# A change to a kernel

A Trainium2 kernel in raw Bass. Each change is traced through the code before it is run; then its result is given, and at the end why.

## The inputs

From the reference program:

~~~python
kernel_name = 'mk_sandwich_d1_jaxref_r4_c83c6a'
~~~

The reference program's inputs, by name, type and shape:

~~~text
L0_attn_x: float32 [1, 4096, 512]
L0_attn_A_log: float32 [512, 16]
L0_attn_D_skip: float32 [512]
L0_attn_W_x: float32 [512, 96]
L0_attn_W_dt: float32 [64, 512]
L0_attn_b_dt: float32 [512]
L0_ffn_gate_w: float32 [512, 8]
L0_ffn_w1: float32 [8, 512, 2048]
L0_ffn_b1: float32 [8, 2048]
L0_ffn_w2: float32 [8, 2048, 512]
L0_ffn_b2: float32 [8, 512]
L0_ffn_wd: float32 [8, 512, 32]
L0_ffn_wu: float32 [8, 32, 512]
L0_ffn_sw1: float32 [512, 2048]
L0_ffn_sb1: float32 [2048]
L0_ffn_sw2: float32 [2048, 512]
L0_ffn_sb2: float32 [512]
L0_ffn_swd: float32 [512, 32]
L0_ffn_swu: float32 [32, 512]
~~~

## The kernel

This version passes the check below. Parts that the changes do not touch are left out, as marked.

~~~python
from contextlib import ExitStack
import concourse.bass as bass
from concourse import mybir
F32 = mybir.dt.float32
F32R = mybir.dt.float32r
I32 = mybir.dt.int32
ALU = mybir.AluOpType
ACT = mybir.ActivationFunctionType
AXX = mybir.AxisListType.X
P = 128
T, D = 4096, 512
NS, RANK = 16, 64
DT = D // P
CH = 512
CT = CH // P
NCH = T // CH
NT = T // P
E, K = 8, 2
CAP = int(T * 1.25 / E)
SLOTS = K * CAP
FF, LR = 4 * D, 32
FC = FF // P
EPS = 1e-5
TG, NG = 2, NS // 2
SHARE = 0.2
def after(eng, sem, value):
    if isinstance(value, int) and value <= 0:
        return
    eng.wait_ge(sem, value)
# ... lines 30 to 32 left out
def prepare(nc, sem, const, early, x, A_log, D_skip, W_x, W_dt, b_dt, dt_d, dtx_d, bc_d, xT_d):
    ident, A_neg, eps, Dg = const["ident"], const["A_neg"], const["eps"], const["Dg"]
    NX = RANK + 2 * NS
    XR = 3
    with ExitStack() as ctx:
        def sb(name, shape, dt=F32):
            return ctx.enter_context(nc.sbuf_tensor(name, shape, dt))
# ... lines 40 to 43 left out
        alog = sb("alog", [P, DT, NS])
# ... lines 45 to 69 left out
        def steps(lead, lag):
            return range(-lead, NCH + lag)
        @block.sync
        def _(sp):
# ... lines 74 to 82 left out
            def store_bc(c):
                sp.wait_ge(s_xpT, c + 1)
                sp.dma_start(bc_d[:, c * CH:(c + 1) * CH], xpT[c % 2][RANK:NX, :]).then_inc(s_obc[c % 2], 16)
            def store_dt(c):
                sp.wait_ge(s_dt, c + 1)
# ... lines 88 to 98 stand in the diff
                for s in range(2):
                    load_pass(sp, dt_d, dtx_d, early, s)
                load_skip(sp, xT_d, early, 0)
            for i in steps(2, 4):
                if 0 <= i + 2 < NCH:
                    load(i + 2)
                if 0 <= i - 1 < NCH:
                    store_xT(i - 1)
                if 0 <= i - 2 < NCH:
# ... lines 108 to 115 stand in the diff
                sp.wait_ge(s_odx[c % 2], (c // 2 + 1) * 16)
            for c in range(NCH - XR, NCH):
                sp.wait_ge(s_oxT[c % XR], (c // XR + 1) * 16)
        @block.gpsimd
        def _(pool):
# ... lines 121 to 127 left out
            for c in range(NCH):
# ... lines 129 to 131 left out
                nc.gpsimd.tensor_scalar(sd[:, :], mv[q][:, :, 1], EPS, None, ALU.add).then_inc(s_sd, 1)
                nc.gpsimd.tensor_scalar(nmr[q][:, :], mv[q][:, :, 0], -1.0, None, ALU.mult).then_inc(s_neg, 1)
# ... lines 134 to 137 left out
                nc.gpsimd.tensor_tensor(nmr[q][:, :], nmr[q][:, :], rstd[q][:, :], ALU.mult).then_inc(s_nm, 1)
        @block.scalar
        def _(act):
# ... lines 141 to 154 left out
            def norm(c):
                act.wait_ge(s_nm, c + 1)
                a, q = xn[c % XR], c % 2
                for t in range(CT):
                    nc.scalar.activation(a[:, t, :], a[:, t, :], ACT.Identity, bias=nmr[q][:, t:t + 1],
                                         scale=rstd[q][:, t:t + 1]).then_inc(s_xn, 1)
            def decay(c):
# ... lines 162 to 165 left out
                nc.scalar.activation(u[:, :, :], u[:, :, :], ACT.Exp, scale=-1.0).then_inc(s_u, 1)
# ... lines 167 to 175 left out
            for i in steps(0, 3):
                if 0 <= i - 1 < NCH:
                    evacuate(i - 1)
                if 0 <= i < NCH:
                    norm(i)
                if 0 <= i - 2 < NCH:
                    decay(i - 2)
                if 0 <= i - 1 < NCH:
                    project(i - 1)
                if 0 <= i - 2 < NCH:
                    log(i - 2)
        @block.vector
        def _(dve):
# ... lines 189 to 198 left out
            def finish(c):
# ... lines 200 to 202 left out
                v.scalar_tensor_tensor(dt[q][:, :, :], psZ[:, :, :], 0.0, lg[:, :, :], ALU.max, ALU.add).then_inc(s_r, 1)
# ... lines 204 to 209 left out
                v.tensor_tensor(dx[q][:, :, :], dt[q][:, :, :], xnT[c % XR][:, :, :], ALU.mult).then_inc(s_dx, 1)
            def one_plus(c):
                dve.wait_ge(s_u, c + 1)
                after(dve, s_lg, c)
                v.tensor_scalar(w1[:, :, :], u[:, :, :], 1.0, None, ALU.add).then_inc(s_w1, 1)
                dve.wait_ge(s_w1, c + 1)
                after(dve, s_dt, c)
                v.scalar_tensor_tensor(low[:, :, :], w1[:, :, :], -1.0, u[:, :, :], ALU.add, ALU.subtract)\
# ... lines 218 to 223 left out
            v.tensor_scalar(A_neg[:, :, :], A_neg[:, :, :], -1.0, None, ALU.mult).then_inc(s_A, 1)
            dve.wait_ge(s_ident, 1)
            dve.wait_ge(s_w, 64)
            for d in range(DT):
                v.tensor_scalar(Dg[:, d, :], ident[:, :], dsk[:, d:d + 1], None, ALU.mult).then_inc(s_Dg, 1)
            for i in steps(0, 3):
                if 0 <= i - 3 < NCH:
                    finish(i - 3)
                if 0 <= i + 1 < NCH:
                    stats(i + 1)
                if 0 <= i - 2 < NCH:
                    one_plus(i - 2)
        @block.tensor
        def _(pe):
# ... lines 238 to 262 left out
            for i in steps(0, 3):
                if 0 <= i - 1 < NCH:
                    turn(i - 1)
                if 0 <= i - 2 < NCH:
                    step_size(i - 2)
                if 0 <= i - 1 < NCH:
                    project(i - 1)
def load_table(sp, bc_d, tiles, sems, base, j, c):
    src = bc_d[base + j * TG:base + (j + 1) * TG, c * CH:(c + 1) * CH]
    sp.dma_start(tiles[j][:, :, :], src.partition_broadcast(P)).then_inc(sems[j], 16)
def load_pass(sp, dt_d, dtx_d, early, s):
    c, d, q = s // DT, s % DT, s % 2
    cols = slice(c * CH, (c + 1) * CH)
    sp.dma_start(early["dts"][q][:, :], dt_d[d, :, cols]).then_inc(early["s_ld"][q], 16)
    sp.dma_start(early["dtx"][q][:, :], dtx_d[d, :, cols]).then_inc(early["s_ld"][q], 16)
def load_skip(sp, xT_d, early, s):
    c, d = s // DT, s % DT
    sp.dma_start(early["sk"][:, :], xT_d[d, :, c * CH:(c + 1) * CH]).then_inc(early["s_sk"], 16)
NU = NS * DT
U_RING, PR_RING = 6, 5
U_LEAD = 5
J = FC + 1
BT = 4
# ... lines 286 to 288 left out
UP_AT = tuple(37 + 3 * j for j in range(J))
# ... lines 290 to 297 left out
END = (NCH + 1) * NU
# ... lines 299 to 302 left out
def mix(nc, sem, const, early, x, dt_d, dtx_d, bc_d, xT_d, w, ws_d, lgT_d, x1_d, xt_d, sh_d):
    ident, A_neg, mv1, Dg = const["ident"], const["A_neg"], const["mv_x1"], const["Dg"]
    Bt, Ct, dts, dtx, sk = (early[n] for n in ("Bt", "Ct", "dts", "dtx", "sk"))
    s_ld, s_sk, s_B, s_C = (early[n] for n in ("s_ld", "s_sk", "s_B", "s_C"))
    PASSES, UNITS = NCH * DT, NCH * NU
    with ExitStack() as ctx:
        def sb(name, shape, dt=F32):
            return ctx.enter_context(nc.sbuf_tensor(name, shape, dt))
# ... lines 311 to 329 left out
        b1T, b2bc = sb("sb1T", [P, FC]), sb("sb2bc", [P, D])
        yst = two("ysh", [P, D]) + xn
        psA = [ctx.enter_context(nc.psum_tensor(f"b_psA{q}", [P, CH], F32)) for q in range(2)]
        psY = ctx.enter_context(nc.psum_tensor("b_psY", [P, CT, P], F32))
# ... lines 334 to 338 left out
        s_ys, s_st, s_mv, s_sd, s_rs, s_nm, s_yn, s_st2, s_mv1, s_sd2, s_rs2, s_nm2 = (
            sem(f"b_{n}") for n in ("y_out", "stats", "meanvar", "var_eps", "rstd", "nmr", "normed", "stats2",
# ... lines 341 to 348 left out
        s_mm1, s_ev, s_g, s_h0a, s_h0, s_hh, s_hl, s_mm2, s_yev = (
# ... lines 350 to 372 left out
        def C_in(eng, g):
            if g % NU < NS:
                eng.wait_ge(s_C[g % NS // TG], (g // NU + 1) * 16)
        def C_of(g):
            return Ct[g % NS // TG][:, g % TG, :]
# ... lines 378 to 381 left out
        def ups_done(n):
            return n // FC * J + n % FC + 2
        @block.sync
        def _(sp):
            def next_pass(s):
                after(sp, s_yc, s - 1)
                load_pass(sp, dt_d, dtx_d, early, s)
            def next_skip(s):
                after(sp, s_yc, s)
                load_skip(sp, xT_d, early, s)
            def used(c, j):
                return (c - 1) * NU + (DT - 1) * NS + (j + 1) * TG
# ... lines 394 to 423 left out
            def store_sh(b, t):
                sp.wait_ge(s_yev, b * BT + t + 1)
                sp.dma_start(rows(sh_d, b, t), yst[t][:, :]).then_inc(s_sh[t], 16)
            def store_logits(b):
                sp.wait_ge(s_ev, b * J + 1)
# ... lines 429 to 435 left out
            sp.dma_start(b2bc[:, :], w["sb2"].partition_broadcast(P)).then_inc(s_bias, 16)
# ... lines 437 to 467 left out
            sp.wait_ge(s_out, 16 * NCH)
# ... lines 469 to 474 left out
        def _(act):
            def decay(g):
# ... lines 477 to 484 left out
                nc.scalar.activation(psA[g % 2][:, :], dts[s % 2][:, :], ACT.Exp,
                                     scale=A_neg[:, s % DT, n:n + 1]).then_inc(s_dA, 1)
            def take(s):
# ... lines 488 to 492 left out
                nc.scalar.copy(ys[c % 2][:, :, d * P:(d + 1) * P], psY[:, :, :]).then_inc(s_ys, 1)
            def norm(c, t):
                act.wait_ge(s_nm, c + 1)
                nc.scalar.activation(ys[c % 2][:, t, :], ys[c % 2][:, t, :], ACT.Identity, bias=nmr[:, t:t + 1],
                                     scale=rstd[:, t:t + 1]).then_inc(s_yn, 1)
            def norm_x1(b, t):
# ... lines 499 to 502 left out
                nc.scalar.activation(xn[t % 2][:, :], ys[b % 2][:, t, :], ACT.Identity, bias=nmr2[:, t:t + 1],
                                     scale=rstd2[:, t:t + 1]).then_inc(s_xn, 1)
# ... lines 505 to 509 left out
            def hidden_out(b, j):
                act.wait_ge(s_mm1, b * J + j + 1)
# ... lines 512 to 523 left out
            def gelus(b, q):
                act.wait_ge(s_ev, b * J + 4 * q + 5)
# ... lines 526 to 534 left out
            def h_hi(b, j):
                n = weight_index(b, j)
                act.wait_ge(s_g, b * 9 + (j - 1) // 2 + 2)
                if n >= HH_RING:
                    act.wait_ge(s_mm2, ups_done(n + 1 - HH_RING))
# ... lines 540 to 558 left out
            for g in range(END):
# ... lines 560 to 564 left out
                if g == NU:
                    act.wait_ge(s_bias, 32)
                    nc.scalar.mul(b2bc[:, :], b2bc[:, :], SHARE).then_inc(s_b02, 1)
# ... lines 568 to 592 left out
        def _(dve):
            nc.vector.memset(carry[:, :], 0.0).then_inc(s_c0, 1)
            dve.wait_ge(s_c0, 1)
            def recur(g):
# ... lines 597 to 601 left out
                nc.vector.tensor_tensor_scan(psA[q][:, :], psA[q][:, :], u[g % U_RING][:, :],
                                             carry[:, k:k + 1], ALU.mult, ALU.add).then_inc(s_h, 1)
# ... lines 604 to 634 left out
            def shared_out(b, t):
                dve.wait_ge(s_mm2, (b + 1) * J)
# ... lines 637 to 641 left out
                nc.vector.scalar_tensor_tensor(yst[t][:, :], psS[t][:, :], SHARE, b2bc[:, :], ALU.mult, ALU.add)\
                    .then_inc(s_yev, 1)
# ... lines 644 to 679 left out
        def _(pool):
            def drive(g):
                s, n = g // NS, g % NS
                if n == 0:
                    loaded(pool, s)
                if g % NU < NS:
                    pool.wait_ge(s_B[n // TG], (g // NU + 1) * 16)
                after(pool, s_h, g - U_RING + 1)
                nc.gpsimd.tensor_tensor(u[g % U_RING][:, :], dtx[s % 2][:, :], Bt[n // TG][:, n % TG, :], ALU.mult)\
# ... lines 689 to 697 left out
            def inverse(c):
                pool.wait_ge(s_mv, (c + 1) * CT)
                after(pool, s_yn, c * CT)
                nc.gpsimd.tensor_scalar(sd[:, :], mv[:, :, 1], EPS, None, ALU.add).then_inc(s_sd, 1)
                nc.gpsimd.tensor_scalar(nmr[:, :], mv[:, :, 0], -1.0, None, ALU.mult).then_inc(s_neg, 1)
# ... lines 703 to 706 left out
                nc.gpsimd.tensor_tensor(nmr[:, :], nmr[:, :], rstd[:, :], ALU.mult).then_inc(s_nm, 1)
            def residual(c, o):
                pool.wait_ge(s_yn, c * CT + o + 2)
                nc.gpsimd.dma_start(ys[c % 2][:, o:o + 2, :],
                                    x[c * CH + o * P:c * CH + (o + 2) * P, :].rearrange("(t p) d -> p t d", p=P),
                                    accum_op=ALU.add).then_inc(s_x1[o // 2], 16)
            def inverse_x1(b):
# ... lines 714 to 716 left out
                nc.gpsimd.tensor_scalar(sd2[:, :], mv1[:, rows, 1], EPS, None, ALU.add).then_inc(s_sd2, 1)
                nc.gpsimd.tensor_scalar(nmr2[:, :], mv1[:, rows, 0], -1.0, None, ALU.mult).then_inc(s_neg2, 1)
# ... lines 719 to 722 left out
                nc.gpsimd.tensor_tensor(nmr2[:, :], nmr2[:, :], rstd2[:, :], ALU.mult).then_inc(s_nm2, 1)
# ... lines 724 to 736 left out
            def load_w2(n):
# ... lines 738 to 740 left out
                if n >= W2_RING:
                    pool.wait_ge(s_mm2, ups_done(n - W2_RING))
# ... lines 743 to 777 left out
        def _(pe):
            def add(g):
                s, n = g // NS, g % NS
# ... lines 781 to 783 left out
                for t in range(CT):
                    last = nc.tensor.matmul(psY[:, t, :], pr[g % PR_RING][:, t * P:(t + 1) * P], ident[:, :],
# ... lines 786 to 788 left out
            def add_skip(s):
                pe.wait_ge(s_sk, (s + 1) * 16)
                for t in range(CT):
                    last = nc.tensor.matmul(psY[:, t, :], sk[:, t * P:(t + 1) * P], Dg[:, s % DT, :],
                                            start=False, stop=True, skip_group_check=True)
                last.then_inc(s_yc, 1)
            def turn(b, t):
                pe.wait_ge(s_xn, b * BT + t + 1)
                if t == 0:
                    after(pe, s_ev, b * J)
# ... lines 799 to 803 left out
            def up(b, j):
# ... lines 805 to 809 left out
                else:
                    n = weight_index(b, j)
                    pe.wait_ge(s_ev, b * J + j)
# ... lines 813 to 819 left out
            def down(b, j):
                if j == 0:
                    after(pe, s_yev, b * BT)
# ... lines 823 to 835 left out
                last.then_inc(s_mm2, 1)
            for g in range(END):
                if g < UNITS:
                    add(g)
                    if g % NS == NS - 1:
                        add_skip(g // NS)
                for b in blocks(g):
# ... lines 843 to 845 left out
                    for j in range(J):
# ... lines 847 to 850 left out
SB = T // (BT * P)
ST = SLOTS // P
EB = ((0, 2), (2, 4), (6, 4))
# ... lines 854 to 860 left out
Y_TILE = ((0, 1), (2, 3, 0, 1), (2, 3, 0, 1))
# ... lines 862 to 864 left out
def experts(nc, sem, const, w, ws_d, lgT_d, x1_d, xt_d, acc_d, w_d):
    ident, eps, mv1 = const["ident"], const["eps"], const["mv_x1"]
    wgt = const["wgt"]
    with ExitStack() as ctx:
        def sb(name, shape, dt=F32, where=ctx):
            return where.enter_context(nc.sbuf_tensor(name, shape, dt))
# ... lines 871 to 880 left out
        yst = [sb(f"yst{q}", [P, D]) for q in range(4)]
        b2bc = sb("b2bc", [P, D])
# ... lines 883 to 886 left out
        wsl = sb("slot_weights", [P, ST])
# ... lines 888 to 890 left out
        RB = sb("RB", [P, K, NT, E], F32, rt)
# ... lines 892 to 902 left out
        late = RB[:, 1, :, :].rearrange("p t e -> p (t e)").bitcast(I32)
        row_i = late[:, 0:K * NT].rearrange("p (k t) -> p k t", k=K)
        hl_i = late[:, K * NT:3 * K * NT].rearrange("p (h k t) -> p h k t", h=2, k=K)
# ... lines 906 to 914 left out
        psY = [ctx.enter_context(nc.psum_tensor(f"c_psY{t}", [P, D], F32)) for t in range(BT)]
        s_raw = [sem(f"c_raw{q}") for q in range(RING)]
        s_pre = [sem(f"c_shared_w{k}") for k in range(len(GROUPS))]
        s_xrow = [sem(f"c_xrow{q}") for q in range(2)]
        s_xg = [sem(f"c_gathered{q}") for q in range(2)]
        s_xts = [sem(f"c_xt_stored{q}") for q in range(2)]
# ... lines 921 to 927 stand in the diff
            sem(f"c_{n}") for n in ("b1_in", "b1_turned", "b1", "b2", "std", "rstd", "nmr"))
        s_norm, s_T, s_xhi, s_xlo = (sem(f"c_{n}") for n in ("normed", "turned", "x_hi", "x_lo"))
        s_mm1, s_gelu, s_hhi, s_hlo, s_mm2, s_yev = (
            sem(f"c_{n}") for n in ("hidden", "gelu", "h_hi", "h_lo", "mm2", "y_out"))
        s_lT, s_lP, s_lg = (sem(f"c_{n}") for n in ("logits_T", "logits_turned", "logits"))
        s_lin, s_lold = sem("c_old_logits_in"), sem("c_old_logits_turned")
        s_rc, s_v, s_ex, s_cum, s_rows, s_low, s_high, s_add, s_idx = (
            sem(f"c_{n}") for n in ("router_consts", "router_step", "router_exp", "cumulated",
                                    "rows", "low_one_hot", "high_one_hot", "slots_added", "expert_slots"))
        s_cf, s_st = sem("c_counts"), sem("c_slot_tokens")
        s_b1e = sem("c_b1_expert")
        g_sp, g_pool, g_pe, g_act, g_dve = (sem(f"c_gate_{n}") for n in ("sp", "pool", "pe", "act", "dve"))
        block = ctx.enter_context(nc.Block("experts"))
        def old_logits(b):
# ... lines 942 to 948 stand in the diff
                        gathered=True, e=e, k=k)
        X_OF = (2, 0, 1)
        def piece(wset, w_):
            W1, W2, WD, WU = wset
            r = raw[w_ % RING]
# ... lines 954 to 970 left out
        def weights_of(e):
            def at(a):
                return a[bass.ds(e, 1), :, :].rearrange("o r c -> (o r) c")
            return at(w["w1"]), at(w["w2"]), at(w["wd"]), at(w["wu"])
        def first_piece(s):
            return 0 if isinstance(s, int) and s == 0 else s * PIECES - 2 * FC
        def first_round(s):
            return 0 if isinstance(s, int) and s == 0 else s * (PIECES // RING) - 2 * FC // RING
# ... lines 979 to 984 stand in the diff
        @block.sync
        def _(sp):
            def load_chunk(s, wset, j):
                for w_ in pieces_of(j):
# ... lines 989 to 995 left out
            def load_pieces(s, wset):
                for j in range(J):
# ... lines 998 to 1011 left out
            def bias2(e, at):
                pass_gate(sp, s_b2w, at["t0"], g_sp)
                sp.dma_start(b2bc[:, :], w["b2"][bass.ds(e, 1), :].rearrange("o d -> (o d)").partition_broadcast(P))\
# ... lines 1015 to 1017 left out
            sp.dma_start(b2bc[:, :], w["sb2"].partition_broadcast(P)).then_inc(s_b2, 16)
            sp.dma_start(graw[:, :, :], w["gate"].rearrange("(a p) e -> p a e", p=P)).then_inc(s_gin, 16)
            for b in range(SB - 1):
                sp.dma_start(old_logits(b), lgT_d[:, b * BT * P:(b + 1) * BT * P]).then_inc(s_lin, 16)
            rows(SB - 1)
# ... lines 1023 to 1025 left out
            bias2(0, expert(0, 0))
            with sp.Fori(1, E) as e:
                load_pieces(e + 1, weights_of(e))
                bias2(e, expert(e, 0))
            for i in range(4):
                sp.wait_ge(s_yst[i], added(E, i))
# ... lines 1032 to 1034 left out
        def _(act):
            def convert(s, w_, used=None):
# ... lines 1037 to 1039 left out
                if used is not None:
                    act.wait_ge(s_mm2, used)
                nc.scalar.copy(hi, view).then_inc(s_whi, 1)
            def convert_chunk(s, j, old=None):
                for w_ in pieces_of(j):
                    convert(s, w_, None if old is None else old["B"] * J + j + 1)
            def normalise(b, t):
                at = shared(b)
                pass_gate(act, s_xrow[t % 2], (at["th"] + t // 2 + 1) * 16, g_act)
                col = b * BT + t
                nc.scalar.activation(xrow[t % 2][:, :], xrow[t % 2][:, :], ACT.Identity,
                                     bias=nm1[:, bass.ds(col, 1)], scale=rs1[:, bass.ds(col, 1)]).then_inc(s_norm, 1)
            def x_hi(at, xb, used, t):
                act.wait_ge(s_T, at["t0"] + t + 1)
                if used is not None:
                    after(act, s_mm1, used)
                nc.scalar.copy(X[xb][0][:, :, t * P:(t + 1) * P], psT[t % 2][:, :, :]).then_inc(s_xhi, 1)
            def weigh_bias(at, t):
                if at["gathered"]:
                    e, k = at["e"], at["k"]
                    i, free = y_free(e, k, t)
# ... lines 1061 to 1071 stand in the diff
                    act.wait_ge(s_mm1, G + j + 1)
                    after(act, s_hlo, G + j)
                    if j == 0:
                        nc.scalar.activation(h32[0:L3, 0:n * P], psH[0][0:L3, 0:n * P], ACT.Gelu).then_inc(s_gelu, 1)
                        if logits:
                            nc.scalar.copy(h32[L3:L3 + E, :], psH[0][L3:L3 + E, :]).then_inc(s_lT, 1)
                    else:
                        if logits and j == 1:
                            act.wait_ge(s_lP, at["B"] + 1)
                        nc.scalar.activation(h32[:, 0:n * P], psH[j % 2][:, 0:n * P], ACT.Gelu,
                                             bias=b1[:, j - 1:j]).then_inc(s_gelu, 1)
                    if nxt and j - 1 in FRONT and FRONT.index(j - 1) < nxt[0]["n"]:
                        x_hi(*nxt, FRONT.index(j - 1))
                    if extra and j in extra:
                        extra[j]()
                    if j in WEIGH_AT and WEIGH_AT.index(j) < n:
                        weigh_bias(at, WEIGH_AT.index(j))
                    if wset is not None and j >= TRAIL:
                        convert_chunk(wset, j - TRAIL, at)
                if wset is not None:
                    for j in range(J - TRAIL, J):
                        convert_chunk(wset, j, at)
# ... lines 1094 to 1098 left out
            for t in range(BT):
                normalise(SB - 1, t)
                x_hi(shared(SB - 1), 1, None, t)
# ... lines 1102 to 1110 left out
            run(shared(SB - 1), b1T[:, E * FC:], logits=True, wset=1, extra={2: exponentials})
# ... lines 1112 to 1118 left out
            for t in range(EB[0][1]):
                x_hi(expert(0, 0), X_OF[0], None, t)
            def expert_blocks(e, last=False):
                def nxt(e_, k):
                    return (expert(e_, k), X_OF[k], (expert(e_, k)["B"] - 2) * J + 1)
                pass_gate(act, s_gelu, expert(e, 0)["B"] * J, g_act)
                nc.scalar.copy(b1e[:, :], b1T[:, bass.ds(e * FC, FC)]).then_inc(s_b1e, 1)
                act.wait_ge(s_b1e, e + 1)
                run(expert(e, 0), b1e, nxt=nxt(e, 1))
                run(expert(e, 1), b1e, nxt=nxt(e, 2))
                if last:
                    run(expert(e, 2), b1e)
                else:
                    run(expert(e, 2), b1e, nxt=nxt(e + 1, 0), wset=e + 2)
# ... lines 1133 to 1136 left out
        def _(pool):
# ... lines 1138 to 1144 left out
            def gather(e, k, t):
                at = expert(e, k)
                pass_gate(pool, s_T, at["t0"] + t - 1, g_pool)
                nc.gpsimd.indirect_dma_start(
                    out=xrow[t % 2][:, :], out_offset=None, in_=xt_d[:, :],
                    in_offset=bass.IndirectOffsetOnAxis(ap=idx[:, EB[k][0] + t:EB[k][0] + t + 1], axis=0),
                    bounds_check=T - 1).then_inc(s_xg[t % 2], 16)
            def slots(e):
                pass_gate(pool, s_idx, e + 1, g_pool)
# ... lines 1154 to 1161 stand in the diff
            def gather_weights(e, k):
                o, n = EB[k]
                pass_gate(pool, s_yev, expert(e - 1, k)["t0"] + n, g_pool)
                for t in range(n):
                    nc.gpsimd.indirect_dma_start(
                        out=wsl[:, o + t:o + t + 1], out_offset=None, in_=w_d[(o + t) * P // CAP][:, :],
                        in_offset=bass.IndirectOffsetOnAxis(ap=idx[:, o + t:o + t + 1], axis=0),
                        bounds_check=T - 1).then_inc(s_wg[k], 16)
            def scatter(e, k):
                at = expert(e, k)
                if k == 0:
                    pass_gate(pool, s_sidx, e + 1, g_pool)
                    for i in range(4):
                        pass_gate(pool, s_yst[i], added(e, i), g_pool)
                for t in range(EB[k][1]):
                    i = Y_TILE[k][t]
                    pass_gate(pool, s_yev, at["t0"] + t + 1, g_pool)
                    nc.gpsimd.indirect_dma_start(
                        out=acc_d[:, :],
# ... lines 1181 to 1186 stand in the diff
            nc.gpsimd.memset(ones[:, :], 1.0).then_inc(s_rc, 1)
            nc.gpsimd.iota(tok[:, :], [[P, NT]], base=1, channel_multiplier=1).then_inc(s_rc, 1)
            nc.gpsimd.iota(spare[:, :].bitcast(I32), [[0, E], [P, ST]], base=T + 1, channel_multiplier=1)\
                .then_inc(s_spare, 1)
            nc.gpsimd.iota(count_i, [[1, P]], base=0, channel_multiplier=0).then_inc(s_rc, 1)
# ... lines 1192 to 1205 left out
                                        ws_d[FC + a:FC + a + n, :, part, :].rearrange("j p x -> p j x"))\
                        .then_inc(s_pre[k], 16)
                if k == 1:
                    lows(0, 0)
            for j in range(J):
                lows(1, j)
            for q in range(2):
                pool.wait_ge(s_xts[q], BT // 2 * 16)
            store_shared(SB - 1)
            slots(0)
            gathers(0, 0, range(2))
            pool.wait_ge(s_wst, K * 16)
            gather_weights(0, 0)
            gathers(0, 1, range(4))
            gather_weights(0, 1)
            def steady(e, last=False):
                gathers(e, 2, range(2))
                scatter(e, 0)
                gathers(e, 2, range(2, 4))
                gather_weights(e, 2)
                if not last:
                    slots(e + 1)
                    gathers(e + 1, 0, range(2))
                    gather_weights(e + 1, 0)
                scatter(e, 1)
                if not last:
                    for j in range(J):
                        lows(e + 2, j)
                    gathers(e + 1, 1, range(2))
                scatter(e, 2)
                if not last:
                    gathers(e + 1, 1, range(2, 4))
# ... lines 1238 to 1241 left out
        @block.vector
        def _(dve):
            def x_lo(at, xb, t):
                dve.wait_ge(s_xhi, at["t0"] + t + 1)
# ... lines 1246 to 1252 stand in the diff
                    after(dve, s_mm2, G + j - 1 if j >= 2 else G)
                    dve.wait_ge(s_gelu, G + j + 1)
                    if j == 0:
                        two, third = ((slice(*r), a[1]) for r in ((0, 2 * LR), (2 * LR, L3)))
                        nc.vector.tensor_copy(hh[0][two], h32[two])
                        nc.vector.tensor_copy(hl[0][third], h32[third]).then_inc(s_hhi, 1)
                        dve.wait_ge(s_hhi, G + 1)
                        nc.vector.tensor_tensor(hh[0][third], h32[third], hl[0][third].bitcast(F32), ALU.subtract)\
                            .then_inc(s_hlo, 1)
                    else:
                        nc.vector.tensor_copy(hh[j % 2][a], h32[a]).then_inc(s_hhi, 1)
# ... lines 1264 to 1269 stand in the diff
                                              psH[0][:, 0:BT * E].rearrange("p (t e) -> p t e", e=E)).then_inc(s_lg, 1)
                    if nxt and j - 1 in FRONT and FRONT.index(j - 1) < nxt[0]["n"]:
                        x_lo(*nxt, FRONT.index(j - 1))
# ... lines 1273 to 1286 stand in the diff
                ins.then_inc(s_v, 1)
                dve.wait_ge(s_v, count[0])
            def over_e(a):
                return a.unsqueeze(2).to_broadcast([P, NT, E])
            v = nc.vector
# ... lines 1292 to 1298 left out
            def probabilities():
                dve.wait_ge(s_ex, 1)
                step(v.tensor_reduce(m8[:, :], lg[:, :, :], AXX, ALU.add))
                step(v.reciprocal(r8[:, :], m8[:, :]))
                step(v.tensor_tensor(lg[:, :, :], lg[:, :, :], over_e(r8[:, :]), ALU.mult))
            def pick(k):
                step(v.tensor_reduce(wgt[:, k, :], lg[:, :, :], AXX, ALU.max))
                step(v.tensor_tensor(RB[:, k, :, :], lg[:, :, :], over_e(wgt[:, k, :]), ALU.is_equal))
                step(v.tensor_tensor(RB[:, k, :, :], RB[:, k, :, :], w8b, ALU.mult))
                step(v.tensor_reduce(mx[:, k, :], RB[:, k, :, :], AXX, ALU.max))
                step(v.tensor_tensor(OH[:, k, :, :], RB[:, k, :, :], over_e(mx[:, k, :]), ALU.is_equal))
                if k + 1 < K:
                    step(v.scalar_tensor_tensor(lg[:, :, :], OH[:, k, :, :], -2.0, lg[:, :, :], ALU.mult, ALU.add))
# ... lines 1312 to 1319 left out
            def sums(k):
                for e in range(E):
                    step(v.tensor_tensor_scan(RA[:, k, :, e], ones[:, 0:NT], RB[:, k, :, e], 0.0, ALU.mult, ALU.add))
            def places():
                step(v.tensor_tensor(RA[:, :, :, :], RA[:, :, :, :], RB[:, :, :, :], ALU.subtract))
                step(v.tensor_tensor(RA[:, :, :, :].rearrange("p k t e -> p (k t e)"),
                                     RA[:, :, :, :].rearrange("p k t e -> p (k t e)"),
                                     psT[0][:, :, :].rearrange("p a b -> p (a b)"), ALU.add))
                step(v.tensor_tensor(RA[:, :, :, :], RA[:, :, :, :], OH[:, :, :, :], ALU.mult))
                step(v.tensor_reduce(pos[:, :, :].rearrange("p k t -> p (k t)"),
                                     RA[:, :, :, :].rearrange("p k t e -> p (k t) e"), AXX, ALU.add))
            def table_rows():
                keep, row, far = (RB[:, 0, i * 8:(i + 1) * 8, :].rearrange("p (k a) e -> p k (a e)", k=K)
                                  for i in range(3))
                step(v.tensor_scalar(keep, pos[:, :, :], float(CAP), None, ALU.is_lt))
                step(v.tensor_tensor(wgt[:, :, :], wgt[:, :, :], keep, ALU.mult))
                for k in range(K):
                    step(v.tensor_scalar(row[:, k, :], mx[:, k, :], -float(SLOTS), float(E * SLOTS + k * CAP),
                                         ALU.mult, ALU.add))
                step(v.tensor_tensor(row, row, pos[:, :, :], ALU.add))
                step(v.tensor_scalar(far, keep, -float(E * SLOTS), float(E * SLOTS), ALU.mult, ALU.add))
                step(v.tensor_tensor(far, far, row, ALU.add))
# ... lines 1342 to 1346 left out
            def expert_slots(e):
                pass_gate(dve, s_T, expert(e, 0)["t0"], g_dve)
                if not (isinstance(e, int) and e == 0):
                    pass_gate(dve, s_wg[2], e * EB[2][1] * 16, g_dve)
                v.tensor_copy(idx[:, :], slot_g[:, bass.ds(e * ST, ST)]).then_inc(s_idx, 1)
            def scatter_rows(e):
                for i in range(4):
                    pass_gate(dve, s_yst[i], added(e, i), g_dve)
                v.tensor_copy(sidx[:, :], slot_s[:, bass.ds(e * ST, ST)]).then_inc(s_sidx, 1)
            def find_slots():
                dve.wait_ge(s_rows, 1)
                for g in range(K * NT):
# ... lines 1359 to 1362 left out
                    v.tensor_scalar(high1[g % HOT], count_f[:, 0:E * ST], hl_f[:, 0, k, t:t + 1], tok_f[:, t:t + 1],
                                    ALU.is_equal, ALU.mult).then_inc(s_high, 1)
# ... lines 1365 to 1367 left out
                v.tensor_scalar(slot_g[:, :], slot_s[:, :], -1.0, 0.0, ALU.add, ALU.max).then_inc(s_st, 1)
                dve.wait_ge(s_st, 2)
                expert_slots(0)
                dve.wait_ge(s_spare, 1)
                v.tensor_copy(spare[:, :], spare[:, :].bitcast(I32)).then_inc(s_slots, 1)
                dve.wait_ge(s_slots, 1)
                v.scalar_tensor_tensor(spare[:, :], slot_s[:, :], 0.0, spare[:, :], ALU.is_equal, ALU.mult).then_inc(s_slots, 1)
                dve.wait_ge(s_slots, 2)
                v.scalar_tensor_tensor(slot_s[:, :], slot_s[:, :], -1.0, spare[:, :], ALU.add, ALU.add).then_inc(s_slots, 1)
                dve.wait_ge(s_slots, 3)
# ... lines 1378 to 1380 left out
            nc.vector.scalar_tensor_tensor(nm1[:, :], mv1[:, :, 0], -1.0, rs1[:, :], ALU.mult, ALU.mult)\
                .then_inc(s_nm, 1)
            for t in range(BT):
                x_lo(shared(SB - 1), 1, t)
            dve.wait_ge(s_lold, 1)
            for q in range(4):
                n = len(range(q, SB - 1, 4))
                nc.vector.tensor_copy(lg[:, :, :].rearrange("p (i q t) e -> p q i (t e)", q=4, t=BT)[:, q, 0:n, :],
                                      psY[q][:, 0:n * BT * E].rearrange("p (i x) -> p i x", i=n)).then_inc(s_lg, 1)
            run(shared(SB - 1), logits=True, extra={
                1: (less_max,), 4: (probabilities,), 5: (lambda: pick(0),), 6: (lambda: pick(1),),
                9: (totals, lambda: sums(0)), 10: (lambda: sums(1),), 11: (places,), 12: (table_rows,)})
            find_slots()
# ... lines 1394 to 1407 stand in the diff
                if at["gathered"]:
                    pe.wait_ge(s_xg[t % 2], (at["th"] - BT // 2 + t // 2 + 1) * 16)
                else:
                    pe.wait_ge(s_norm, at["t0"] + t + 1)
                after(pe, s_xlo, at["t0"] + t - 1)
# ... lines 1413 to 1423 left out
            def run(at, xb, s, logits=False, nxt=None, extra=None):
                G, n = at["B"] * J, at["n"]
                Xh, Xl = X[xb]
                cols = slice(0, n * P)
                def up(j):
# ... lines 1429 to 1432 left out
                    after(pe, s_gelu, G + j - 1 if j >= 2 else G)
                    if j == 0:
                        pe.wait_ge(s_xlo, at["t0"] + n)
                        wh, wl = L1h, L1l
                        if logits:
                            pe.wait_ge(s_glo, 1)
                    else:
                        wh, wl = W1h[:, j - 1, :, :], W1l[:, j - 1, :, :]
                    if logits and j == 2:
                        pe.wait_ge(s_lg, 5)
                    out = psH[j % 2][0:L3 + E if j == 0 else P, cols]
                    products(out, [((wh[:, d, :], wl[:, d, :]), (Xh[:, d, cols], Xl[:, d, cols]))
# ... lines 1445 to 1457 stand in the diff
                        for i, (a, b) in enumerate(((hh, wh), (hh, wl), (hl, wh))):
                            last = nc.tensor.matmul(psY[t][:, :], a[j % 2][:, c], b,
                                                    start=False, stop=(j == J - 1 and i == 2))
                    last.then_inc(s_mm2, 1)
                up(0)
                for j in range(J):
                    if j + 1 < J:
                        up(j + 1)
                    if logits and j == 0:
                        pass_gate(pe, s_lT, at["B"] + 1, g_pe)
# ... lines 1468 to 1471 left out
                    if nxt and j in FRONT and FRONT.index(j) < nxt["n"]:
                        t = FRONT.index(j)
                        turn(nxt, t)
                    if extra and j in extra:
                        extra[j]()
                    down(j)
            for t in range(BT):
                turn(shared(SB - 1), t)
# ... lines 1480 to 1483 left out
            pe.wait_ge(s_lin, (SB - 1) * 16)
            for t in range(NT - BT):
                b = t // BT
                k, o = b % 4 * 32, (b // 4 * BT + t % BT) * E
                last = nc.tensor.transpose(psY[b % 4][:, o:o + E], old_logits(b)[:, t % BT * P:(t % BT + 1) * P],
# ... lines 1489 to 1497 left out
            run(shared(SB - 1), 1, 0, logits=True, extra={8: cumulate})
# ... lines 1499 to 1507 left out
            for t in range(EB[0][1]):
                turn(expert(0, 0), t)
            def expert_blocks(e, last=False):
                run(expert(e, 0), X_OF[0], e + 1, nxt=expert(e, 1))
                run(expert(e, 1), X_OF[1], e + 1, nxt=expert(e, 2))
                run(expert(e, 2), X_OF[2], e + 1, nxt=None if last else expert(e + 1, 0))
# ... lines 1514 to 1516 left out
def tail(nc, sem, const, x1_d, acc_d, out):
    eps = const["eps"]
    G = 2
    NG = NT // G
    with ExitStack() as ctx:
        def tiles(name, *shape):
            return [ctx.enter_context(nc.sbuf_tensor(f"d_{name}{g}", [P, G, *shape], F32)) for g in range(NG)]
        y, x1r = tiles("y", D), tiles("x1", D)
        st, mv, sd, rs, nm = tiles("st", 6), tiles("mv", 2), tiles("sd"), tiles("rs"), tiles("nm")
        s_y, s_x1 = ([sem(f"d_{n}{g}") for g in range(NG)] for n in ("sum_in", "x1_in"))
# ... lines 1527 to 1530 left out
        def rows(a, g):
            return a[g * G * P:(g + 1) * G * P, :].rearrange("(t p) d -> p t d", p=P)
        @block.sync
        def _(sp):
            for g in range(NG):
                sp.dma_start(y[g][:, :, :], rows(acc_d, g)).then_inc(s_y[g], 16)
                sp.dma_start(x1r[g][:, :, :], rows(x1_d, g)).then_inc(s_x1[g], 16)
        @block.gpsimd
        def _(pool):
            for g in range(NG):
                pool.wait_ge(s_x, (g + 1) * G)
                pool.dma_start(rows(out, g), y[g][:, :, :]).then_inc(s_out, 16)
            pool.wait_ge(s_out, NG * 16)
        @block.scalar
        def _(act):
            for g in range(NG):
                act.wait_ge(s_mv, (g + 1) * G)
                nc.scalar.activation(sd[g][:, :], mv[g][:, :, 1], ACT.Sqrt, bias=eps[:, :]).then_inc(s_sd, 1)
                act.wait_ge(s_nm, g + 1)
                for t in range(G):
                    nc.scalar.activation(y[g][:, t, :], y[g][:, t, :], ACT.Identity, bias=nm[g][:, t:t + 1],
                                         scale=rs[g][:, t:t + 1]).then_inc(s_n, 1)
        @block.vector
        def _(dve):
            v = nc.vector
            def stats(g):
                dve.wait_ge(s_y[g], 16)
                for t in range(G):
                    v.bn_stats(st[g][:, t, :], y[g][:, t, :]).then_inc(s_st, 1)
                for t in range(G):
                    dve.wait_ge(s_st, g * G + t + 1)
                    v.bn_aggr(mv[g][:, t, :], st[g][:, t, :]).then_inc(s_mv, 1)
            def scale(g):
# ... lines 1564 to 1566 left out
                v.scalar_tensor_tensor(nm[g][:, :], mv[g][:, :, 0], -1.0, rs[g][:, :], ALU.mult, ALU.mult)\
                    .then_inc(s_nm, 1)
            def residual(g):
                dve.wait_ge(s_x1[g], 16)
                for t in range(G):
                    dve.wait_ge(s_n, g * G + t + 1)
                    v.tensor_tensor(y[g][:, t, :], y[g][:, t, :], x1r[g][:, t, :], ALU.add).then_inc(s_x, 1)
            for g in range(NG + 2):
                if g < NG:
                    stats(g)
                if 1 <= g <= NG:
                    scale(g - 1)
                if g >= 2:
                    residual(g - 2)
_INS = dict(x="L0_attn_x", A_log="L0_attn_A_log", D_skip="L0_attn_D_skip", W_x="L0_attn_W_x", W_dt="L0_attn_W_dt",
# ... lines 1582 to 1584 left out
def program(nc, a, out):
    with ExitStack() as ctx:
        def sem(name):
            return ctx.enter_context(nc.semaphore(name))
# ... lines 1589 to 1591 left out
        bc_d, xT_d = dram("bc_d", (2 * NS, T)), dram("xT_d", (DT, P, T))
        ws_d, lgT_d = dram("ws_d", (2 * FC, P, 2, D)), dram("lgT_d", (E, T))
        x1_d, xt_d, acc_d = dram("x1_d", (T, D)), dram("xt_d", (T, D)), dram("acc_d", (T + SLOTS, D))
# ... lines 1595 to 1597 left out
        with ExitStack() as scans:
            def tile(name, shape):
                return scans.enter_context(nc.sbuf_tensor(name, shape, F32))
            const["A_neg"], const["Dg"] = tile("A_neg", [P, DT, NS]), tile("skip_diagonal", [P, DT, P])
            kept, own = [], []
            early = dict(Bt=[tile(f"Bt{k}", [P, TG, CH]) for k in range(NG)],
                         Ct=[tile(f"Ct{k}", [P, TG, CH]) for k in range(NG)],
# ... lines 1605 to 1612 left out
            early.update(s_ld=[sem_kept(f"b_pass_loaded{q}") for q in range(2)], s_sk=sem_kept("b_skip_loaded"),
                         s_B=[sem_kept(f"b_B_loaded{k}") for k in range(NG)],
                         s_C=[sem_kept(f"b_C_loaded{k}") for k in range(NG)])
            prepare(nc, sem_of_phase, const, early, a["x"], a["A_log"], a["D_skip"], a["W_x"], a["W_dt"], a["b_dt"],
                    dt_d, dtx_d, bc_d, xT_d)
# ... lines 1618 to 1620 left out
            mix(nc, sem_of_phase, const, early, a["x"], dt_d, dtx_d, bc_d, xT_d, a, ws_d, lgT_d, x1_d, xt_d, acc_d)
# ... lines 1622 to 1624 left out
        experts(nc, sem, const, a, ws_d, lgT_d, x1_d, xt_d, acc_d, w_d)
        tail(nc, sem, const, x1_d, acc_d, out)
# ... lines 1627 to 1639 left out
~~~

## The check

Each version is built for the chip and then run in the instruction-level simulator with its race detector on. The run must end, and the outputs must be finite and agree with the reference within bounds. A version can fail by a data race, a semaphore race, a deadlock, NaN or inf, wrong values, a read of memory that it has not written, or a refusal by the build. The simulator fills memory that was never written with NaN and refuses most reads of bytes that still belong to an earlier tile.

## Change 1, to the kernel above

~~~diff
--- before.py
+++ after.py
@@ -88,11 +88,11 @@
                 sp.dma_start(columns(dt_d, c), dt[c % 2][:, :, :]).then_inc(s_odt[c % 2], 16)
                 sp.wait_ge(s_dx, c + 1)
                 sp.dma_start(columns(dtx_d, c), dx[c % 2][:, :, :]).then_inc(s_odx[c % 2], 16)
-            def load_first_scans():
+            def load_first_tables(j):
                 sp.wait_ge(s_obc[0], 16)
-                for j in range(NG):
-                    load_table(sp, bc_d, early["Bt"], early["s_B"], 0, j, 0)
-                    load_table(sp, bc_d, early["Ct"], early["s_C"], NS, j, 0)
+                load_table(sp, bc_d, early["Bt"], early["s_B"], 0, j, 0)
+                load_table(sp, bc_d, early["Ct"], early["s_C"], NS, j, 0)
+            def load_first_passes():
                 sp.wait_ge(s_odt[0], 16)
                 sp.wait_ge(s_odx[0], 16)
                 sp.wait_ge(s_oxT[0], 16)
@@ -108,8 +108,10 @@
                     store_bc(i - 2)
                 if 0 <= i - 3 < NCH:
                     store_dt(i - 3)
-                if i == 5:
-                    load_first_scans()
+                if 0 <= i - 3 < NG:
+                    load_first_tables(i - 3)
+                if i == NCH + 1:
+                    load_first_passes()
             for c in range(NCH - 2, NCH):
                 sp.wait_ge(s_obc[c % 2], (c // 2 + 1) * 16)
                 sp.wait_ge(s_odt[c % 2], (c // 2 + 1) * 16)
@@ -921,7 +923,8 @@
         s_yst = [sem(f"c_y_added{q}") for q in range(4)]
         s_wg = [sem(f"c_weights_gathered{k}") for k in range(len(EB))]
         s_wT, s_wTc, s_wst, s_b2w = (sem(f"c_{n}") for n in ("weights_turned", "weights_rows", "weights_stored", "b2_weighed"))
-        s_spare, s_slots, s_sidx = (sem(f"c_{n}") for n in ("spare_rows", "slot_rows", "scatter_rows"))
+        s_spare, s_slots, s_sidx, s_share = (
+            sem(f"c_{n}") for n in ("spare_rows", "slot_rows", "scatter_rows", "share"))
         s_whi, s_wlo, s_pad, s_gin, s_ghi, s_glo = (
             sem(f"c_{n}") for n in ("weights_hi", "weights_lo", "pad", "gate_in", "gate_hi", "gate_lo"))
         s_bin, s_bt, s_b1, s_b2, s_sd, s_rs, s_nm = (
@@ -942,7 +945,7 @@
             a = (OH if b < 4 else RB)[:, :, :, :].rearrange("p k t e -> p (k t e)")
             return a[b % 4 * 32:b % 4 * 32 + E, :]
         def shared(b):
-            return dict(B=0, t0=0, th=0, n=BT, gathered=False, row=b * BT)
+            return dict(B=0, t0=0, th=0, n=BT, gathered=False, row=b * BT, k=2)
         def expert(e, k):
             o, n = EB[k]
             return dict(B=e * 3 + 1 + k, t0=e * ST + BT + o, th=e * (ST // 2) + (BT + o) // 2, n=n,
@@ -979,6 +982,9 @@
         SHARED_W = (w["sw1"], w["sw2"], w["swd"], w["swu"])
         def added(e, i):
             return (1 + e * Y_USES[i]) * 16
+        def y_out(at, t):
+            k = at["k"]
+            return yst[Y_TILE[k][t]][:, :], wsl[:, EB[k][0] + t:EB[k][0] + t + 1]
         def y_free(e, k, t):
             i = Y_TILE[k][t]
             return i, (1 + e * Y_USES[i] + Y_TURN[k][t]) * 16
@@ -1061,11 +1067,11 @@
                     pass_gate(act, s_b2, (e + 2) * 16, g_act)
                     pass_gate(act, s_wg[k], (e + 1) * EB[k][1] * 16, g_act)
                     pass_gate(act, s_yst[i], free, g_act)
-                    scale = wsl[:, EB[k][0] + t:EB[k][0] + t + 1]
                 else:
-                    i, scale = t, SHARE
                     act.wait_ge(s_b2, 16)
-                nc.scalar.mul(yst[i][:, :], b2bc[:, :], scale).then_inc(s_b2w, 1)
+                    act.wait_ge(s_share, 1)
+                out, scale = y_out(at, t)
+                nc.scalar.mul(out, b2bc[:, :], scale).then_inc(s_b2w, 1)
             def run(at, b1, logits=False, nxt=None, wset=None, extra=None):
                 G, n = at["B"] * J, at["n"]
                 for j in range(J):
@@ -1154,8 +1160,9 @@
             def store_shared(b):
                 for t in range(BT):
                     pool.wait_ge(s_yev, t + 1)
-                    nc.gpsimd.dma_start(acc_d[(b * BT + t) * P:(b * BT + t + 1) * P, :], yst[t][:, :])\
-                        .then_inc(s_yst[t], 16)
+                    i = Y_TILE[2][t]
+                    nc.gpsimd.dma_start(acc_d[(b * BT + t) * P:(b * BT + t + 1) * P, :], yst[i][:, :])\
+                        .then_inc(s_yst[i], 16)
             def gathers(e, k, ts):
                 for t in ts:
                     gather(e, k, t)
@@ -1181,6 +1188,7 @@
                         out_offset=bass.IndirectOffsetOnAxis(ap=sidx[:, EB[k][0] + t:EB[k][0] + t + 1], axis=0),
                         in_=yst[i][:, :], in_offset=None, bounds_check=T + SLOTS - 1,
                         compute_op=ALU.add).then_inc(s_yst[i], 16)
+            nc.gpsimd.memset(wsl[:, :], SHARE).then_inc(s_share, 1)
             nc.gpsimd.memzero(L1h[:, :, :]).then_inc(s_pad, 1)
             nc.gpsimd.memzero(L1l[:, :, :]).then_inc(s_pad, 1)
             nc.gpsimd.memset(U[:, :], 1.0).then_inc(s_rc, 1)
@@ -1246,7 +1254,12 @@
                 cols = slice(t * P, (t + 1) * P)
                 nc.vector.tensor_tensor(X[xb][1][:, :, cols], psT[t % 2][:, :, :], X[xb][0][:, :, cols].bitcast(F32),
                                         ALU.subtract).then_inc(s_xlo, 1)
-            def run(at, logits=False, nxt=None, extra=None):
+            def leave(at, t):
+                dve.wait_ge(s_mm2, (at["B"] + 1) * J)
+                dve.wait_ge(s_b2w, at["t0"] + t + 1)
+                out, scale = y_out(at, t)
+                nc.vector.scalar_tensor_tensor(out, psY[t][:, :], scale, out, ALU.mult, ALU.add).then_inc(s_yev, 1)
+            def run(at, logits=False, nxt=None, extra=None, late=None):
                 G, n = at["B"] * J, at["n"]
                 for j in range(J):
                     a = (slice(0, P), slice(0, n * P))
@@ -1264,6 +1277,9 @@
                         dve.wait_ge(s_hhi, G + j + 1)
                         nc.vector.tensor_tensor(hl[j % 2][a], h32[a], hh[j % 2][a].bitcast(F32), ALU.subtract)\
                             .then_inc(s_hlo, 1)
+                    if late is not None and j == 0:
+                        for t in (2, 3):
+                            leave(late, t)
                     if logits and j == 0:
                         dve.wait_ge(s_lP, at["B"] + 1)
                         nc.vector.tensor_copy(lg[:, at["row"]:at["row"] + BT, :],
@@ -1273,14 +1289,8 @@
                     if extra and j in extra:
                         for part in extra[j]:
                             part()
-                dve.wait_ge(s_mm2, G + J)
-                for t in range(n):
-                    dve.wait_ge(s_b2w, at["t0"] + t + 1)
-                    i, scale = t, SHARE
-                    if at["gathered"]:
-                        i, scale = Y_TILE[at["k"]][t], wsl[:, EB[at["k"]][0] + t:EB[at["k"]][0] + t + 1]
-                    nc.vector.scalar_tensor_tensor(yst[i][:, :], psY[t][:, :], scale, yst[i][:, :], ALU.mult, ALU.add)\
-                        .then_inc(s_yev, 1)
+                for t in range(2):
+                    leave(at, t)
             count = [0]
             def step(ins):
                 count[0] += 1
@@ -1394,14 +1404,16 @@
             for t in range(EB[0][1]):
                 x_lo(expert(0, 0), X_OF[0], t)
             def expert_blocks(e, last=False):
-                run(expert(e, 0), nxt=(expert(e, 1), X_OF[1]), extra={12: (lambda: scatter_rows(e),)})
+                run(expert(e, 0), late=expert(e - 1, 2), nxt=(expert(e, 1), X_OF[1]), extra={12: (lambda: scatter_rows(e),)})
                 run(expert(e, 1), nxt=(expert(e, 2), X_OF[2]))
                 if not last:
                     expert_slots(e + 1)
-                run(expert(e, 2), nxt=None if last else (expert(e + 1, 0), X_OF[0]))
+                run(expert(e, 2), late=expert(e, 1), nxt=None if last else (expert(e + 1, 0), X_OF[0]))
             with dve.Fori(0, E - 1) as e:
                 expert_blocks(e)
             expert_blocks(E - 1, last=True)
+            for t in (2, 3):
+                leave(expert(E - 1, 2), t)
         @block.tensor
         def _(pe):
             def turn(at, t):
@@ -1445,13 +1457,14 @@
                                    for d in range(DT)]).then_inc(s_mm1, 1)
                 def down(j):
                     if j == 0:
-                        after(pe, s_yev, at["t0"])
                         if logits:
                             pe.wait_ge(s_lg, 4)
                     pe.wait_ge(s_hlo, G + j + 1)
                     for t in range(n):
                         c = slice(t * P, (t + 1) * P)
                         if j == 0:
+                            if at["gathered"]:
+                                pe.wait_ge(s_yev, at["t0"] - (2 if at["k"] == 1 else 4) + min(t, 1 if at["k"] == 1 else 3) + 1)
                             last = nc.tensor.matmul(psY[t][:, :], hh[0][0:L3, c], L2[:, :], start=True, stop=False)
                             continue
                         wh, wl = W2h[:, j - 1, :], W2l[:, j - 1, :]
~~~

### Trace

1. The hunks, in order:
 - prepare, sync queue: `load_first_scans` is split into `load_first_tables(j)` (Bt/Ct table j, waits `s_obc[0]`) and `load_first_passes` (waits `s_odt[0]`, `s_odx[0]`, `s_oxT[0]`).
 - prepare, sync loop: tables go out at i-3 in 0..NG-1, passes at i == NCH+1.
 - experts: new semaphore `s_share`.
 - `shared(b)` gains k=2.
 - New `y_out(at, t)` returns `yst[Y_TILE[k][t]]` and a `wsl` column.
 - ACT `weigh_bias`: the shared scale comes from `wsl` after `s_share`, and the target is `yst[Y_TILE[2][t]]`.
 - Pool `store_shared`: source and semaphore index become `Y_TILE[2][t]`.
 - Pool: memset of all `wsl` to SHARE, incrementing `s_share`.
 - DVE: new `leave(at, t)`, and `run` gets `late`.
 - DVE `run`: `late` tiles 2 and 3 are evacuated at j == 0.
 - DVE `run` end: only tiles 0 and 1 are left, where all n were before.
 - DVE `expert_blocks`: `late=` for blocks 0 and 2, and two final `leave` calls.
 - PE `down`: the `s_yev` wait becomes one per tile at j == 0, for gathered blocks only.

2. Table loads. NCH = 8 and NG = 8, so `steps(2, 4)` is -2..11 and tables 0..7 go out at i = 3..10. `store_bc(0)` is issued at i = 2. At i = 3 the wait `s_obc[0] >= 16` runs after `store_bc(1)`, which counts on `s_obc[1]`. Can a second store fill the count? `store_bc(2)` on `s_obc[0]` is issued at i = 4, after the i = 3 wait passed on the queue. Only store 0 can meet the first wait, and the later ones are already true. The read is `bc_d` columns 0..511, written by store 0 alone.

3. Pass loads. At i = 9, `s_odt[0] >= 16` follows `store_dt(0)` at i = 3, with stores 2, 4 and 6 issued at i = 5, 7 and 9. Could stores 0 and 2 mix their counts? The reuse wait on `dt[0]` falls in omitted lines 200 to 209. The old call at i == 5 also came after `store_dt(2)`, so the move adds no new kind of overlap in the printed lines. The destinations `early["dts"]`, `early["dtx"]` and `early["sk"]` get the same loads as before. Nothing printed turns this into a fault.

4. `wsl` columns. CAP = 640, SLOTS = 1280, ST = 10. The shared block with k=2 uses columns 6..9 and yst tiles 2, 3, 0, 1. The writer is Pool's memset with a float value into SBUF, legal for that engine. ACT waits `s_share >= 1` before reading column 6+t, and DVE's `leave` reads it after `s_b2w`, which ACT increments later. The reads are covered.

5. Overwrite of `wsl`. `gather_weights(0, 2)` waits for `s_yev` at `expert(-1, 2)["t0"] + 4`. That t0 is -10 + 4 + 6 = 0, so the value is 4, all shared evacuations. The first gathers into columns 0..5 follow `store_shared` on Pool, whose `s_yev` waits chain back through DVE and ACT to `s_share`. An order exists if those waits are ever met.

6. Who increments `s_yev` for the shared block? In the old `run`, the end loop was over n = 4, giving `s_yev` = 4 when `run(shared(SB - 1), ...)` returned. Now the end loop is `for t in range(2): leave(at, t)`, and the DVE call for shared passes no `late`. So `s_yev` is 2 on return. Tiles 2 and 3 are left to `run(expert(e, 0), late=expert(e - 1, 2), ...)` at e = 0. There `expert(-1, 2)` has B = -3 + 1 + 2 = 0, t0 = 0, k = 2, so the waits and tiles name the shared block. The arithmetic is right; the time of the call has to be checked.

7. Who waits for those two? Pool runs `store_shared(SB - 1)`, then `slots(0)`, then `gathers(0, 0, range(2))`. Inside `store_shared`, `pool.wait_ge(s_yev, t + 1)` for t = 0, 1 passes with 1 and 2. At t = 2 it needs 3, with `s_yev` at 2. Pool's sequencer stops there, ahead of `slots(0)` and every xrow gather.

8. Can DVE get to `leave(expert(-1, 2), 2)` meanwhile? After the shared run it does `find_slots()`, then `x_lo(expert(0, 0), X_OF[0], t)` for t = 0, 1. The first waits `s_xhi >= at["t0"] + t + 1` = 5. `s_xhi` comes from ACT's `x_hi`, which waits `s_T >= 5`. That count comes from PE's `turn(expert(0, 0), 0)`, which for a gathered block does `pe.wait_ge(s_xg[t % 2], (at["th"] - BT // 2 + t // 2 + 1) * 16)`. With th = 2 this is 16 on `s_xg[0]`. The only printed increment of `s_xg` is in Pool's `gather`, behind the stopped `store_shared`.

9. Might an omitted line supply the missing increments? `leave` is a new name, so unchanged lines cannot call it. `find_slots()` is line 1393 and the hunk starts at 1394 with the `x_lo` loop, so nothing is hidden between them. The shared run's `extra` entries are router steps. PE, ACT and Pool do not produce `s_yev`. The cycle stands: Pool waits for DVE (`s_yev` 3), DVE for ACT (`s_xhi` 5), ACT for PE (`s_T` 5), PE for Pool (`s_xg[0]` 16).

10. Even past `x_lo`, the `late` call at j == 0 sits after `dve.wait_ge(s_gelu, G + j + 1)` and the `s_hhi` wait of expert block 0, which need the same gathered rows. A second cycle closes in the same place.

11. PE waits at j == 0. For expert(0, 0), t0 = 4 gives 4 - 4 + min(t, 3) + 1 = 1 and 2, met by the shared tiles 0 and 1. For k = 1, t0 = 6 gives 5, 6, 6, 6, while psY[2] and psY[3] were freed at `s_yev` 3 and 4 by the late calls. For k = 2, t0 = 10 gives 7, 8, 9, 10. With DVE order (0,0): 3, 4 late, then 5, 6; (0,1): 7, 8; (0,2): 9, 10 late, then 11, 12; each count names the right tile. The shared `down(0)` loses only a wait for value 0, and keeps `s_lg >= 4`. These are sound, but are not reached for experts.

12. Weighing. The prepare moves and the `wsl` memset show no earlier fault. The ring of step 8 does not depend on timing: Pool needs a third `s_yev` before it issues the gathers that the third `s_yev` needs. The run is expected to stop at the end of the shared block, before any expert block starts.

Verdict before the run: it deadlocks (chance of passing: 3 in 100).

### Result

The version deadlocked.

~~~text
DeadlockException: Deadlock detected!
simulate(): machine quiescent with 9 timeline(s) still parked — deadlock:
  Core 0: PL waits for DVE, DVE waits for ACT, ACT waits for PE, PE waits for PL.
  The program has branches, so an instruction said to be still to come may never run.
  Core 0: PL is stuck at I-18935 (DMACopy, kernel.py:1164): c_y_out (Sem172) is 2 and must be >= 3. DVE I-19896 (TensorScalarPtr, kernel.py:1261) would add 1, but comes 11 instructions after I-19860, where DVE is stuck; 21 more instructions would add to it.
  Core 0: DVE is stuck at I-19860 (TensorTensor, kernel.py:1255): c_x_hi (Sem165) is 4 and must be >= 5. ACT I-17912 (TensorCopy, kernel.py:1062) would add 1, but ACT is stuck at it; 19 more instructions would add to it.
  Core 0: ACT is stuck at I-17912 (TensorCopy, kernel.py:1062): c_turned (Sem164) is 4 and must be >= 5. PE I-21417 (Matmult, kernel.py:1426) would add 1, but comes 4 instructions after I-21413, where PE is stuck; 19 more instructions would add to it.
  Core 0: PE is stuck at I-21413 (EventSemaphore, just before kernel.py:1426): c_gathered0 (Sem131) is 0 and must be >= 16. PL I-18944 (DMACopy, kernel.py:1154) would add 16, but comes 5 instructions after I-18935, where PL is stuck; 9 more instructions would add to it.
  Core 0: SP is stuck at I-17393 (EventSemaphore
~~~

## Trying a fix

Steps 6 to 9 found it: PL holds at c_y_out 2 of 3, DVE at c_x_hi 4 of 5, ACT at c_turned 4 of 5, PE at c_gathered0 0 of 16. Shared tiles 2 and 3 must leave before `find_slots()`, once only, so expert block 0 takes no `late`.

~~~diff
--- before.py
+++ after.py
@@ -1401,14 +1401,18 @@
                 1: (less_max,), 4: (probabilities,), 5: (lambda: pick(0),), 6: (lambda: pick(1),),
                 9: (totals, lambda: sums(0)), 10: (lambda: sums(1),), 11: (places,), 12: (table_rows,)})
+            for t in (2, 3):
+                leave(shared(SB - 1), t)
             find_slots()
             for t in range(EB[0][1]):
                 x_lo(expert(0, 0), X_OF[0], t)
             def expert_blocks(e, last=False):
-                run(expert(e, 0), late=expert(e - 1, 2), nxt=(expert(e, 1), X_OF[1]), extra={12: (lambda: scatter_rows(e),)})
+                before = None if isinstance(e, int) and e == 0 else expert(e - 1, 2)
+                run(expert(e, 0), late=before, nxt=(expert(e, 1), X_OF[1]), extra={12: (lambda: scatter_rows(e),)})
                 run(expert(e, 1), nxt=(expert(e, 2), X_OF[2]))
                 if not last:
                     expert_slots(e + 1)
                 run(expert(e, 2), late=expert(e, 1), nxt=None if last else (expert(e + 1, 0), X_OF[0]))
-            with dve.Fori(0, E - 1) as e:
+            expert_blocks(0)
+            with dve.Fori(1, E - 1) as e:
                 expert_blocks(e)
             expert_blocks(E - 1, last=True)
~~~

With the two added calls `s_yev` reaches 4 before `find_slots()`, so `store_shared` runs through and the gathers go out. Expert 0 is peeled off the DVE loop and adds no second evacuation of the shared tiles, so every later count stays as traced in step 11. The new risks are the peeled integer copy beside the other engines' loops, whose left-out gate helper is unseen, and a fault in the expert blocks that the deadlock hid. Both look smaller than the gain. Chance of passing: 80 in 100.

The patched version passed the check.

The pass confirms that evacuating shared tiles 2 and 3 before `find_slots()` breaks the ring and that the later `s_yev` counts hold; it does not show the peeled DVE loop safe on a chip, where it was not run. It cures the fault. It gives up the deferral for the shared block alone; the experts keep theirs. Another place to mend, not tried here, is Pool's order, with `store_shared(SB - 1)` after `gathers(0, 0, range(2))`.

## Why change 1 failed

A wait placed ahead of the work that its own count depends on can never be met, whatever the timing. The rule comes from the code: each engine's queue is in order, and the simulator's message agrees with it. Before the change, DVE's loop over all n tiles at the end of `run` completed the shared block's evacuations before DVE went on to expert 0, so `store_shared` depended on no gather.

A chip would be harmed too (not run), since the Trainium skill on debugging hangs names an unsatisfiable set of semaphore waits as a cause of hangs.

The trace in hindsight. The verdict before the run was right, and by the real cause. Steps 6 to 8 decided it, and they hold. Recounted: `expert(-1, 2)["t0"]` = 0, `th` = 2 for `expert(0, 0)`, and the waits in step 11 of 1, 2, then 5, 6, 6, 6, then 7 to 10. Step 3 rested on left-out lines for the reuse of `dt[0]`. Step 9 ruled out unseen increments of `s_yev`; the message supports that, as the nearest one it names is DVE's late instruction. The patched version leaves the prepare loads and the `wsl` memset as they were, so the doubts about them ended in no failure in the simulator. It also keeps PE's waits per tile, which the failing run never reached in an expert block.

To carry over. When part of a producer's work is deferred into a later block, find each wait whose count includes the deferred part. Check that nothing queued behind that wait is needed, directly or through other engines, for the later block to reach the deferred part.
